# A change to a kernel

A Trainium2 kernel in raw Bass. Each change is traced through the code before it is run; then its result is given, and at the end why.

## The kernel

This version passes the check below. Parts that the changes do not touch are left out, as marked.

~~~python
from contextlib import ExitStack
import math
import numpy as np
import concourse.bass as bass
from concourse import mybir
F32 = mybir.dt.float32
BF16 = mybir.dt.bfloat16
F16 = mybir.dt.float16
U16 = mybir.dt.uint16
ALU = mybir.AluOpType
ACT = mybir.ActivationFunctionType
AX = mybir.AxisListType
P = 128
B, L, C = 4, 512, 128
TPB = L // P
TPL = B * TPB
LN_EPS = 1e-5
XW = L + 8
# ... lines 19 to 25 stand in the diff
INNER = HEADS * DH
PAIRS = HEADS // 2
WIN = 32
WPT = P // WIN
FF = int(C * 4 * 2 / 3)
FCH = -(-FF // P)
BIAS = 2 * FF + FCH * P
FFN_COLS = BIAS + 2 * FCH + 3
# ... lines 34 to 39 stand in the diff
STEPS_ALL = QUARTERS + 9
def alibi_attention(nc, args, state, first_weights):
    x, eye, wqkvT, woT, bo, q_const, k_const, relu_const, slope_const = args
    x_shift, x1_tok, ident, identb, halfneg, eps = state
    with ExitStack() as ctx:
        def sb(name, shape, dt=F32):
            return ctx.enter_context(nc.sbuf_tensor(name, shape, dt))
        def sem(name):
            return ctx.enter_context(nc.semaphore(name))
        w_sb = sb("a_w", [P, 3 * C])
# ... lines 50 to 53 left out
        qT = sb("a_qT", [AROWS, AH, L], BF16)
        kT = sb("a_kT", [AROWS, AH, L], BF16)
        q_tok = sb("a_q_tok", [P, TPB, AH, 64], BF16)
        k_tok = sb("a_k_tok", [P, TPB, AH, 64], BF16)
        qkv = sb("a_qkv", [P, TPL, 3 * C])
        factor = sb("a_factor", [P, 3])
        scaled = sb("a_scaled", [P, 2, TPB, C])
        rest = sb("a_rest", [P, 2, TPB, C])
        v_ext = sb("a_v_ext", [P, TPB, AH, 32])
        xT = sb("a_xT", [P, 2, TPB, P])
        negmax = sb("a_negmax", [P, TPB, 4])
        m_rest = sb("a_m_rest", [P, TPB, 4])
        m_tok = sb("a_m_tok", [P, TPB, 3, 4], BF16)
        mT = sb("a_mT", [12, L], BF16)
        prob = sb("a_prob", [P, 2, 4, L])
        oT = sb("a_oT", [P, L])
# ... lines 70 to 72 left out
        total = sb("a_total", [P, TPB, P])
        stats = sb("a_stats", [P, TPB, 6])
        mv = sb("a_mv", [P, TPB, 2])
        rstd = sb("a_rstd", [P, TPB])
        x1 = sb("a_x1", [P, TPB, P])
        max_bank = [ctx.enter_context(nc.psum_tensor(f"a_max{i}", [P, L], F32)) for i in range(2)]
# ... lines 79 to 85 stand in the diff
            sem, ["a_turnq_mm", "a_turnk_mm", "a_qT_ok", "a_kT_ok", "a_p1_mm", "a_max_ok", "a_m_ok", "a_m_mm",
                  "a_mT_ok", "a_mrow_ok"])
        sT_mm, exp_ok, o_mm, oT_ok, back_mm, rden_ok, o_ok, oc_mm, oc_ok, y_mm = map(
            sem, ["a_sT_mm", "a_exp_ok", "a_o_mm", "a_oT_ok", "a_back_mm", "a_rden_ok", "a_o_ok", "a_oc_mm", "a_oc_ok",
                  "a_y_mm"])
# ... lines 91 to 116 stand in the diff
            sp.dma_start(kT[64:AROWS].bitcast(U16), k_const).then_inc(loaded, 16)
# ... lines 118 to 186 stand in the diff
                last.then_inc(back_mm, 1)
            def project(b):
                if b:
                    pe.wait_ge(xT_ok, b)
                for t in range(TPB):
                    last = pe.matmul(misc[:, t, :], x1_tok[:, b * TPB + t, :], ident[:], start=True, stop=True,
                                     is_transpose=True)
                last.then_inc(xT_mm, 1)
                pe.wait_ge(xT_ok, b + 1)
                if b:
                    pe.wait_ge(qkv_ok, 2 * b)
# ... lines 198 to 288 stand in the diff
                return act.activation(out, in_, ACT.Copy)
            def turned_x(b):
                act.wait_ge(xT_mm, b + 1)
                if b > 1:
                    act.wait_ge(qkv_mm, b - 1)
                copy(xT[:, b % 2], misc[:]).then_inc(xT_ok, 1)
# ... lines 295 to 334 stand in the diff
            pool.memset(halfneg[:], -0.5)
            pool.memset(eps[:], LN_EPS)
            pool.memset(factor[:, 0:1], float(AD) ** -0.5)
            pool.memset(factor[:, 1:3], 1.0)
# ... lines 339 to 498 stand in the diff
    return to, wqkv[layer][:, at:at + INNER // 2].rearrange("p (q d) -> p q d", d=DH)
def fold_values(nc, wqkv, wo, wv_in, wo_in, loaded, wvo, ident):
    with ExitStack() as ctx:
        wvT = ctx.enter_context(nc.sbuf_tensor("wvT", [P, 2, PAIRS, P], F32))
        turned = ctx.enter_context(nc.psum_tensor("v_turned", [P, PAIRS, P], F32))
        folded = [ctx.enter_context(nc.psum_tensor(f"v_folded{a}", [P, PAIRS, P], F32)) for a in range(2)]
        turn_mm, wvT_ok, fold_mm, even_ok, odd_ok = (
            ctx.enter_context(nc.semaphore(n)) for n in ("v_turn_mm", "wvT_ok", "fold_mm", "wvo_even_ok", "wvo_odd_ok"))
# ... lines 507 to 517 left out
            def turn(l):
                pe.wait_ge(loaded[l % STAGED], 48 * (l // STAGED + 1))
                if l:
                    pe.wait_ge(wvT_ok, l)
                for p in range(PAIRS):
                    last = pe.matmul(turned[:, p, :], wv_in[:, l % STAGED, p * P:(p + 1) * P], ident[:], start=True, stop=True, is_transpose=True)
                last.then_inc(turn_mm, 1)
# ... lines 525 to 538 left out
        def _(act):
            for l in range(DEPTH):
# ... lines 541 to 544 left out
                if l:
                    act.wait_ge(fold_mm, l)
                    act.activation(wvo[:, l - 1, 0:HEADS:2, :], folded[0][:], ACT.Copy).then_inc(even_ok, 1)
            act.wait_ge(fold_mm, DEPTH)
            act.activation(wvo[:, DEPTH - 1, 0:HEADS:2, :], folded[0][:], ACT.Copy).then_inc(even_ok, 1)
        @block.vector
        def _(dve):
            for l in range(DEPTH):
                dve.wait_ge(fold_mm, l + 1)
                dve.tensor_copy(wvo[:, l, 1:HEADS:2, :], folded[1][:]).then_inc(odd_ok, 1)
def projection_block(wqk, wqkv, layer, part, half):
    to = wqk[:, layer % 2, part, half, :].rearrange("p (h d) -> p h d", d=DH // 2)
# ... lines 557 to 565 stand in the diff
        def ps(name, shape):
            return ctx.enter_context(nc.psum_tensor(name, shape, F32))
        def sem(name):
            return ctx.enter_context(nc.semaphore(name))
# ... lines 570 to 578 stand in the diff
        sumk = sb("sumk", [P, L])
        sumq = sb("sumq", [P, L])
        rk = sb("rk", [P, L])
        rq = sb("rq", [P, 2, TPB * GH])
        rq_sum = sb("rq_sum", [P, TPB * GH])
# ... lines 584 to 593 left out
        prob = sb("prob", [P, 2, TPB * GH, 2 * WIN])
# ... lines 595 to 604 left out
        xnT = sb("xnT", [P, L])
        hid = sb("hid", [P, FCH, L])
        bank_a = ps("bank_a", [P, 2, L])
# ... lines 608 to 614 stand in the diff
            sem, ["xk_mm", "xt_mm", "xnT_mm", "gate_mm", "lin_mm", "ff_mm"])
        sqk_ok, sqq_ok, lnk_ok, rk_ok, lnq_ok, rq_ok, exp_ok, z01_ok, z23_ok, xk_ok, xnT_ok, gelu_ok = map(
            sem, ["sqk_ok", "sqq_ok", "lnk_ok", "rk_ok", "lnq_ok", "rq_ok", "exp_ok", "z01_ok", "z23_ok", "xk_ok",
                  "xnT_ok", "gelu_ok"])
        sqk0_ok, sqq0_ok, pk2_ok, pq2_ok = map(sem, ["sqk0_ok", "sqq0_ok", "pk2_ok", "pq2_ok"])
        pk_ok, pq_ok, floor_ok, den_ok, rden_ok, pT_ok, mask_ok, max_ok, floorq_ok, lower_ok = map(
            sem, ["pk_ok", "pq_ok", "floor_ok", "den_ok", "rden_ok", "pT_ok", "mask_ok", "max_ok", "floorq_ok", "lower_ok"])
        xa_ok, xf_ok, bn_ok, mv_ok, xn_ok, hid_ok = map(sem, ["xa_ok", "xf_ok", "bn_ok", "mv_ok", "xn_ok", "hid_ok"])
        sumk_ok, sumq_ok, rotk_ok, kfin_ok, qfin_ok, pn_ok, eps_ok, rstd_ok = map(
            sem, ["sumk_ok", "sumq_ok", "rotk_ok", "kfin_ok", "qfin_ok", "pn_ok", "eps_ok", "rstd_ok"])
        kpad_in, qpair_in, prev_in = sem("kpad_in"), sem("qpair_in"), sem("prev_in")
        def after(eng, s, n, each=1):
# ... lines 627 to 638 left out
        def cols(u, lo=0, hi=P, shift=0):
            at = (u % B) * XW + shift
            return x_shift[lo:hi, at:at + L]
        def tile_cols(u, t):
            at = (u % B) * XW + t * P
            return x_shift[:, at:at + P]
# ... lines 645 to 659 stand in the diff
                        sp.dma_start(*projection_block(wqk_sb, wqkv, layer, part, half)).then_inc(qk_loaded, 16)
            def step(s):
                n = s
                layer, left = divmod(s - 4 * B - LAG_FF - 2, 16)
                if left == 0 and 0 <= layer < DEPTH - 1:
                    after(sp, xf_ok, B * layer + B - 1)
                    sp.dma_start(ffn_sb[:], ffn[layer + 1]).then_inc(ffn_loaded, 16)
                if quarter(n):
                    after(sp, qfin_ok, n)
                    after(sp, s_mm, n - 1)
                    for p in range(2):
                        for half in range(2):
                            sp.dma_start(qpair[64 * half:64 * half + 64, p, :],
                                         qfin[64 * p:64 * p + 64, half, :]).then_inc(qpair_in, 16)
                    after(sp, kfin_ok, n)
                    for hh in range(GH):
                        p, e = hh // 2, hh % 2
                        for half in range(2):
                            to = 64 * half + 32 * e
                            sp.dma_start(kpad[to:to + 32, p, e, WIN:WIN + L],
                                         kfin[32 * hh:32 * hh + 32, half, :]).then_inc(kpad_in, 16)
                u = rows_at(s)
                if u is not None:
                    after(sp, xk_ok, u)
                    after(sp, z_mm, 4 * (u - 2) + 3)
                    sp.dma_start(xk_prev[WIN:P, u % 2], xk_own[0:P - WIN, u % 2]).then_inc(prev_in, 16)
                    sp.dma_start(xk_prev[0:WIN, u % 2, 1:TPB], xk_own[P - WIN:P, u % 2, 0:TPB - 1]).then_inc(prev_in, 16)
                layer, left = divmod(s, 16)
                if left == 2 and layer + 1 < DEPTH:
                    after(sp, q_mm, 16 * layer - 1)
                    load_projection(layer + 1)
# ... lines 691 to 713 left out
            def project_out(n):
                u, g = divmod(n, GROUPS)
                for hh in range(GH):
                    last = pe.matmul(bank_y[:].rearrange("p (t w q) -> p t w q", w=WPT, q=WIN),
                                     wvo[:, layer_of(u), GH * g + hh, :],
                                     zT[:, n % 2, :, :, hh, :].rearrange("p w t q -> p t w q"),
                                     start=(g == 0 and hh == 0), stop=(g == GROUPS - 1 and hh == GH - 1),
                                     skip_group_check=True)
                last.then_inc(y_mm, 1)
            def scores(n):
                for t in range(TPB):
                    for p in range(2):
                        for w in range(WPT):
                            at = t * P + w * WIN
                            c = (t % 2) * 2 * P + p * P
                            last = pe.matmul(bank_z[WIN * w:WIN * w + WIN, t // 2, c:c + P],
                                             qpair[:, p, at:at + WIN],
                                             kpad[:, p, :, at:at + 2 * WIN], start=True, stop=True,
                                             skip_group_check=True)
                last.then_inc(s_mm, 1)
# ... lines 734 to 737 left out
            def turn(out, tiles, mm):
                for t in range(TPB):
                    last = pe.matmul(out[:, t * P:(t + 1) * P], tiles(t), ident[:], start=True, stop=True,
                                     is_transpose=True)
                last.then_inc(mm, 1)
# ... lines 743 to 825 left out
            def copy(out, in_):
                return act.activation(out, in_, ACT.Copy)
# ... lines 828 to 1048 left out
        def sb(name, shape, dt=F32):
            return ctx.enter_context(nc.sbuf_tensor(name, shape, dt))
        def sem(name):
            return ctx.enter_context(nc.semaphore(name))
        feat = sb("feat", [P, TPB, P])
        total = sb("total", [P, TPB, P])
# ... lines 1055 to 1058 left out
        turned = ctx.enter_context(nc.psum_tensor("f_turned", [P, TPB, P], F32))
        feat_ok, turn_mm, sum_ok, bn_ok, mv_ok, eps_ok, rstd_ok, y_ok, stored = map(
            sem, ["feat_ok", "turn_mm", "sum_ok", "f_bn_ok", "f_mv_ok", "f_eps_ok", "f_rstd_ok", "f_y_ok", "stored"])
# ... lines 1062 to 1118 left out
    half = np.arange(0, DH, 2, dtype=np.float32)
# ... lines 1120 to 1127 left out
    rows = np.stack([cos * scale, sin * scale, cos * inv, sin * inv]).astype(np.float32)
# ... lines 1129 to 1132 left out
    ok = (j >= i) & (j <= i + WIN)
# ... lines 1134 to 1139 left out
        part = (a.astype(np.float32).view(np.uint32) & np.uint32(0xFFFF0000)).view(np.float32)
# ... lines 1141 to 1155 left out
        for part in three_parts(slope * inside):
# ... lines 1157 to 1160 left out
        for part in three_parts(np.broadcast_to(slope, (AH, L))):
# ... lines 1162 to 1168 left out
    high = value.astype(np.float16)
# ... lines 1170 to 1172 left out
def attention_then_local_layers(nc, A, out):
    with ExitStack() as ctx:
        def sb(name, shape, dt=F32):
            return ctx.enter_context(nc.sbuf_tensor(name, shape, dt))
        ident = sb("ident", [P, P])
        identb = sb("identb", [P, P], BF16)
        halfneg = sb("halfneg", [P, HEADS])
        eps = sb("eps", [P, TPB])
        wqk_sb = sb("wqk_sb", [P, 2, 2, 2, INNER // 2])
        ffn_sb = sb("ffn_sb", [P, FFN_COLS])
# ... lines 1183 to 1185 left out
        qk_loaded, ffn_loaded = (ctx.enter_context(nc.semaphore(n)) for n in ("qk_loaded", "ffn_loaded"))
        vo_loaded = [ctx.enter_context(nc.semaphore(f"vo{k}_loaded")) for k in range(STAGED)]
        first_weights = []
        for k in range(STAGED):
            first_weights += [(*value_half(wv_in, k, A["wqkv"], k, a), vo_loaded[k]) for a in range(2)]
            first_weights += [(wo_in[:, k], A["wo"][k], vo_loaded[k])]
        for part in range(2):
# ... lines 1193 to 1198 stand in the diff
                             A["relu_const"], A["slope_const"]), (x_shift, x1_tok, ident, identb, halfneg, eps),
                        first_weights)
# ... lines 1201 to 1208 stand in the diff
        return np.concatenate([a[:, DH // 2:], a[:, :DH // 2]], -1)
    a = {"x": i["L0_attn_q"]}
    a["a_wqkv"] = np.concatenate([i[n].T for n in ("L0_attn_Wq", "L0_attn_Wk", "L0_attn_Wv")], 1)
    a["a_wo"] = i["L0_attn_Wo"].T
    a["a_bo"] = i["L0_attn_bo"].reshape(1, C)
    wqkv = i["L0_ffn_Wqkv"]
# ... lines 1215 to 1222 left out
    columns = [i[n][:, :, None] for n in ("L0_ffn_b2", "L0_ffn_ln_g", "L0_ffn_ln_b")]
# ... lines 1224 to 1236 left out
    A = {n[3:]: nc.dram_tensor(n, v.shape, mybir.dt.from_np(v.dtype), kind="ExternalInput").ap()
         for n, v in arrays.items()}
# ... lines 1239 to 1242 left out
~~~

## The check

Each version is built for the chip and then run in the instruction-level simulator with its race detector on. The run must end, and the outputs must be finite and agree with the reference within bounds. A version can fail by a data race, a semaphore race, a deadlock, NaN or inf, wrong values, a read of memory that it has not written, or a refusal by the build. The simulator fills memory that was never written with NaN and refuses most reads of bytes that still belong to an earlier tile.

## Change 1, to the kernel above

~~~diff
--- before.py
+++ after.py
@@ -19,7 +19,6 @@
 AH, AD = 16, 8
 AROWS = 64 + 36
 SLOPE_PARTS = [1 if (h + 1) * 8 % AH == 0 else 2 for h in range(AH)]
-STEPS = 4 * 3
 DEPTH = 6
 TILES = DEPTH * TPL
 HEADS, DH = 16, 64
@@ -34,6 +33,7 @@
 STAGED = 3
 GH = 4
 GROUPS = HEADS // GH
+AG = B * 4
 UNITS = DEPTH * B
 QUARTERS = UNITS * GROUPS
 LAG_FF = 7
@@ -79,7 +79,8 @@
         sT_bank = ctx.enter_context(nc.psum_tensor("a_sT", [P, 4, L], F32))
         o_bank = ctx.enter_context(nc.psum_tensor("a_o", [P, L], F32))
         misc = ctx.enter_context(nc.psum_tensor("a_misc", [P, TPB, P], F32))
-        loaded, boot, k_zero, step_ok = sem("a_loaded"), sem("a_boot"), sem("a_k_zero"), sem("a_step_ok")
+        rows_in, loaded = sem("a_rows_in"), sem("a_loaded")
+        boot, k_zero, step_ok = sem("a_boot"), sem("a_k_zero"), sem("a_step_ok")
         xT_mm, xT_ok, qkv_mm, qkv_ok, v_ok, split_ok, cut_ok, chain = map(
             sem, ["a_xT_mm", "a_xT_ok", "a_qkv_mm", "a_qkv_ok", "a_v_ok", "a_split_ok", "a_cut_ok", "a_chain"])
         turnq_mm, turnk_mm, qT_ok, kT_ok, p1_mm, max_ok, m_ok, m_mm, mT_ok, mrow_ok = map(
@@ -91,26 +92,17 @@
         sum_ok, res_ok, bn_ok, mv_ok, eps_ok, rstd_ok, x1_ok, x1T_mm, xw_ok = map(
             sem, ["a_sum_ok", "a_res_ok", "a_bn_ok", "a_mv_ok", "a_eps_ok", "a_rstd_ok", "a_x1_ok", "a_x1T_mm",
                   "a_xw_ok"])
-        def upto(eng, s, b, per_batch, count):
-            n = b * per_batch + count
-            if isinstance(n, int) and n <= 0:
-                return
-            eng.wait_ge(s, n)
-        def run(batch, eng, tail):
-            batch(0, False, True)
-            with eng.Fori(1, B - 1) as b:
-                batch(b, True, True)
-            batch(B - 1, True, False)
-            if tail is not None:
-                tail(B - 1)
+        def upto(eng, s, n):
+            if n > 0:
+                eng.wait_ge(s, n)
         def rows(b):
-            return x1_tok[:, bass.ds(b * TPB, TPB), :]
+            return x1_tok[:, b * TPB:(b + 1) * TPB, :]
         block = ctx.enter_context(nc.Block())
         @block.sync
         def _(sp):
-            sp.dma_start(ident[:], eye).then_inc(loaded, 16)
-            sp.dma_start(x1_tok[:], x.rearrange("b (t p) c -> p (b t) c", p=P)).then_inc(loaded, 16)
-            sp.dma_start(w_sb[:], wqkvT).then_inc(loaded, 16)
+            sp.dma_start(ident[:], eye).then_inc(rows_in, 16)
+            sp.dma_start(x1_tok[:], x.rearrange("b (t p) c -> p (b t) c", p=P)).then_inc(rows_in, 16)
+            sp.dma_start(w_sb[:], wqkvT).then_inc(rows_in, 16)
             sp.dma_start(wo_sb[:], woT).then_inc(loaded, 16)
             sp.dma_start(bo_sb[:], bo.broadcast_to([P, C])).then_inc(loaded, 16)
             sp.dma_start(qT[64:AROWS].bitcast(U16), q_const).then_inc(loaded, 16)
@@ -118,69 +110,85 @@
             sp.dma_start(relu_sb[:].bitcast(U16), relu_const).then_inc(loaded, 16)
             sp.dma_start(slope_sb[:].bitcast(U16), slope_const).then_inc(loaded, 16)
             for to, weights, arrived in first_weights:
-                sp.dma_start(to, weights).then_inc(arrived, 16)
-            def batch(b, behind, ahead):
-                for g in range(4):
-                    upto(sp, mT_ok, b, 4, g + 1)
-                    for piece in range(3):
-                        sp.dma_start(qT[48 + piece:49 + piece, 4 * g:4 * g + 4, :], mT[4 * piece:4 * piece + 4, :]
-                                     ).then_inc(mrow_ok, 16)
-            run(batch, sp, None)
-            sp.wait_ge(mrow_ok, B * 4 * 3 * 16)
+                sp.dma_start(to, weights, allow_slow_non_contiguous=True).then_inc(arrived, 16)
+            for G in range(AG):
+                g = G % 4
+                upto(sp, mT_ok, G + 1)
+                for piece in range(3):
+                    sp.dma_start(qT[48 + piece:49 + piece, 4 * g:4 * g + 4, :], mT[4 * piece:4 * piece + 4, :]
+                                 ).then_inc(mrow_ok, 16)
+            sp.wait_ge(mrow_ok, AG * 3 * 16)
         @block.tensor
         def _(pe):
-            def first_pass(b, g, units):
+            def first_pass(G, units):
+                upto(pe, qT_ok, turned[0])
+                upto(pe, kT_ok, turned[0])
                 for unit in units:
-                    i, h, u = unit // 4, 4 * g + unit % 4, 16 * g + unit
-                    upto(pe, max_ok, b, 64, u - 1)
+                    i, h, u = unit // 4, 4 * (G % 4) + unit % 4, 16 * G + unit
+                    upto(pe, max_ok, u - 1)
                     out = max_bank[u % 2]
                     pe.matmul(out[:], qT[:, h, i * P:(i + 1) * P], kT[:, h, :], start=True, stop=True)
                     for piece in range(SLOPE_PARTS[h]):
                         last = pe.matmul(out[:, i * P:(i + 1) * P], relu_sb[:, 0, :], slope_sb[:, h, piece, :],
                                          start=False, stop=True, skip_group_check=True)
                     last.then_inc(p1_mm, 1)
-            def turn_maxima(b, g):
-                upto(pe, m_ok, b, 4, g + 1)
-                if g == 0:
-                    upto(pe, sum_ok, b, 1, 0)
-                elif g == 1:
-                    upto(pe, mT_ok, b, 4, 1)
-                    upto(pe, xw_ok, b, 1, 0)
-                else:
-                    upto(pe, o_ok, b, 4, g - 1)
+                    issued[0] = u + 1
+            def turn(G):
+                if G % 4 == 0:
+                    upto(pe, split_ok, 2 if G == 0 else 4 + 2 * (G // 4))
+                if G == 1:
+                    upto(pe, split_ok, 4)
+                upto(pe, max_ok, issued[0])
+                for tok, bank, mm, ok in ((q_tok, max_bank[0], turnq_mm, qT_ok), (k_tok, max_bank[1], turnk_mm, kT_ok)):
+                    upto(pe, ok, G)
+                    for k in range(2):
+                        p = 2 * (G % 4) + k
+                        for t in range(TPB):
+                            last = pe.matmul(bank[:].bitcast(BF16)[:, (4 * k + t) * P:(4 * k + t + 1) * P],
+                                             tok[:, t, 2 * p:2 * p + 2, :].rearrange("p h n -> p (h n)"), identb[:],
+                                             start=True, stop=True, is_transpose=True)
+                    last.then_inc(mm, 1)
+                turned[0] = G + 1
+            def turn_maxima(G):
+                b = G // 4
+                upto(pe, m_ok, G + 1)
+                upto(pe, o_ok, G - 1)
+                if G % 4 == 1:
+                    upto(pe, sum_ok, b)
+                if G % 4 == 2:
+                    upto(pe, xw_ok, b)
                 for t in range(TPB):
                     last = pe.matmul(misc[0:12, 0:2, :].bitcast(BF16).rearrange("p a n -> p (a n)")[
                         :, t * P:(t + 1) * P],
                         m_tok[:, t].rearrange("p a h -> p (a h)"), identb[:], start=True, stop=True,
                         is_transpose=True)
                 last.then_inc(m_mm, 1)
-            def scores(b, g, j, half):
+            def scores(G, j, half):
                 if j == 0 and half == 0:
-                    pe.wait_ge(mrow_ok, (b * 4 + g + 1) * 48)
-                u = 8 * g + 2 * j + half
-                upto(pe, exp_ok, b, 32, u - 1)
+                    pe.wait_ge(mrow_ok, (G + 1) * 48)
+                upto(pe, exp_ok, 8 * G + 2 * j + half - 1)
                 for n in range(2):
-                    h = 4 * g + 2 * half + n
+                    h = 4 * (G % 4) + 2 * half + n
                     out = sT_bank[:, 2 * half + n, :]
                     pe.matmul(out, kT[:, h, j * P:(j + 1) * P], qT[:, h, :], start=True, stop=True)
                     for piece in range(SLOPE_PARTS[h]):
                         last = pe.matmul(out[:, j * P:(j + 1) * P], relu_sb[:, 1, :], slope_sb[:, h, piece, :],
                                          start=False, stop=True, skip_group_check=True)
                 last.then_inc(sT_mm, 1)
-            def weigh(b, g, j):
-                upto(pe, exp_ok, b, 32, 8 * g + 2 * j + 2)
+            def weigh(G, j):
+                upto(pe, exp_ok, 8 * G + 2 * j + 2)
                 if j == 0:
-                    upto(pe, oT_ok, b, 4, g)
+                    upto(pe, oT_ok, G)
+                    upto(pe, v_ok, G // 4 + 1)
                 for n in range(4):
-                    last = pe.matmul(o_bank[32 * n:32 * n + 32, :], v_ext[:, j, 4 * g + n, :],
+                    last = pe.matmul(o_bank[32 * n:32 * n + 32, :], v_ext[:, j, 4 * (G % 4) + n, :],
                                      prob[:, j % 2, n, :], start=(j == 0), stop=(j == TPB - 1),
                                      skip_group_check=True)
                 last.then_inc(o_mm, 1)
-            def turn_back(b, g):
-                upto(pe, oT_ok, b, 4, g + 1)
-                upto(pe, mT_ok, b, 4, g + 2 if g < 3 else 4)
-                if g == 3:
-                    upto(pe, o_ok, b, 4, 3)
+            def turn_back(G):
+                upto(pe, oT_ok, G + 1)
+                upto(pe, mT_ok, min(G + 2, AG))
+                upto(pe, o_ok, G)
                 for t in range(TPB):
                     last = pe.matmul(misc[:, t, :], oT[:, t * P:(t + 1) * P], ident[:], start=True, stop=True,
                                      is_transpose=True)
@@ -198,91 +206,70 @@
                 for t in range(TPB):
                     last = pe.matmul(sT_bank[:, t, 0:3 * C], xT[:, b % 2, t, :], w_sb[:], start=True, stop=True)
                 last.then_inc(qkv_mm, 1)
-            def turn(b, n):
-                if n == 0:
-                    upto(pe, split_ok, b, 2, 2)
-                    upto(pe, max_ok, b, 64, 0)
-                for tok, bank, mm, ok in ((q_tok, max_bank[0], turnq_mm, qT_ok), (k_tok, max_bank[1], turnk_mm, kT_ok)):
-                    upto(pe, ok, b, 4, n)
-                    for k in range(2):
-                        p = 2 * n + k
-                        for t in range(TPB):
-                            last = pe.matmul(bank[:].bitcast(BF16)[:, (4 * k + t) * P:(4 * k + t + 1) * P],
-                                             tok[:, t, 2 * p:2 * p + 2, :].rearrange("p h n -> p (h n)"), identb[:],
-                                             start=True, stop=True, is_transpose=True)
-                    last.then_inc(mm, 1)
             def turn_outputs(b):
-                upto(pe, o_ok, b, 4, 4)
+                upto(pe, o_ok, 4 * b + 4)
                 for t in range(TPB):
                     last = pe.matmul(misc[:, t, :], o_tok[:, t].rearrange("p h d -> p (h d)"), ident[:],
                                      start=True, stop=True, is_transpose=True)
                 last.then_inc(oc_mm, 1)
             def project_out(b):
-                upto(pe, oc_ok, b, 1, 1)
+                upto(pe, oc_ok, b + 1)
                 for t in range(TPB):
                     last = pe.matmul(misc[:, t, :], ocT[:, t, :], wo_sb[:], start=True, stop=True)
                 last.then_inc(y_mm, 1)
             def turn_x1(b):
-                upto(pe, x1_ok, b, 1, 1)
-                upto(pe, sum_ok, b, 1, 1)
+                upto(pe, x1_ok, b + 1)
+                upto(pe, sum_ok, b + 1)
+                upto(pe, o_ok, min(4 * b + 5, AG))
                 for t in range(TPB):
                     last = pe.matmul(misc[:, t, :], x1[:, t, :], ident[:], start=True, stop=True, is_transpose=True)
                 last.then_inc(x1T_mm, 1)
-            def tail(b):
-                turn_back(b, 3)
-                turn_outputs(b)
-                project_out(b)
-                turn_x1(b)
-            def batch(b, behind, ahead):
-                if not behind:
-                    pe.wait_ge(qkv_ok, 2 * B)
-                    for n in range(4):
-                        turn(b, n)
-                upto(pe, qT_ok, b, 4, 4)
-                upto(pe, kT_ok, b, 4, 4)
-                first_pass(b, 0, range(4))
-                if behind:
-                    turn_back(b - 1, 3)
-                first_pass(b, 0, range(4, 8))
-                if behind:
-                    turn_outputs(b - 1)
-                first_pass(b, 0, range(8, 12))
-                if behind:
-                    project_out(b - 1)
-                first_pass(b, 0, range(12, 16))
-                turn_maxima(b, 0)
-                first_pass(b, 1, range(4))
-                for half in range(2):
-                    scores(b, 0, 0, half)
-                if behind:
-                    upto(pe, mT_ok, b, 4, 1)
-                    turn_x1(b - 1)
-                for g in range(4):
-                    for j in range(3):
-                        for half in range(2):
-                            if g < 3:
-                                first_pass(b, g + 1, range(4 * j + 4 + 2 * half, 4 * j + 6 + 2 * half))
-                            scores(b, g, j + 1, half)
-                        if g == 3 and ahead:
-                            turn(b + 1, j)
-                        weigh(b, g, j)
-                        if j == 0 and g:
-                            turn_back(b, g - 1)
-                    if g < 3:
-                        turn_maxima(b, g + 1)
-                    if g < 2:
-                        first_pass(b, g + 2, range(4))
-                    if g == 3 and ahead:
-                        turn(b + 1, 3)
-                    weigh(b, g, 3)
-                    if g < 3:
-                        for half in range(2):
-                            scores(b, g + 1, 0, half)
-            pe.wait_ge(loaded, 16 * 9)
+            def group(G):
+                b, g = divmod(G, 4)
+                for j in range(3):
+                    for half in range(2):
+                        if G + 1 < AG:
+                            first_pass(G + 1, range(4 * j + 4 + 2 * half, 4 * j + 6 + 2 * half))
+                        if j == 1 and half == 1 and G + 2 < AG:
+                            turn(G + 2)
+                        scores(G, j + 1, half)
+                    weigh(G, j)
+                    if j == 0 and G:
+                        turn_back(G - 1)
+                    if j == 1 and g == 0 and b:
+                        turn_outputs(b - 1)
+                    if j == 1 and g == 1 and b:
+                        turn_x1(b - 1)
+                    if j == 2 and g == 0 and b:
+                        project_out(b - 1)
+                if G + 1 < AG:
+                    turn_maxima(G + 1)
+                if G + 2 < AG:
+                    first_pass(G + 2, range(4))
+                weigh(G, 3)
+                if G + 1 < AG:
+                    for half in range(2):
+                        scores(G + 1, 0, half)
+            issued, turned = [0], [0]
+            pe.wait_ge(rows_in, 16 * 3)
             pe.wait_ge(boot, 4)
             for b in range(B):
                 project(b)
-            run(batch, pe, tail)
+            pe.wait_ge(loaded, 16 * 6)
+            pe.wait_ge(qkv_ok, 2 * B)
+            turn(0)
+            first_pass(0, range(16))
+            turn_maxima(0)
+            turn(1)
+            first_pass(1, range(4))
+            for half in range(2):
+                scores(0, 0, half)
+            for G in range(AG):
+                group(G)
+            turn_back(AG - 1)
+            turn_outputs(B - 1)
+            project_out(B - 1)
+            turn_x1(B - 1)
         @block.scalar
         def _(act):
             def copy(out, in_):
@@ -295,40 +282,44 @@
             def projections(b):
                 act.wait_ge(qkv_mm, b + 1)
                 copy(qkv[:, b * TPB:b * TPB + 2, :], sT_bank[:, 0:2, 0:3 * C]).then_inc(qkv_ok, 1)
-            def tail(b):
-                upto(act, oc_mm, b, 1, 1)
-                upto(act, y_mm, b, 1, 0)
+            def turned_outputs(b):
+                upto(act, oc_mm, b + 1)
+                upto(act, y_mm, b)
                 copy(ocT[:], misc[:]).then_inc(oc_ok, 1)
-            def batch(b, behind, ahead):
-                if behind:
-                    tail(b - 1)
-                upto(act, o_mm, b, 16, 0)
-                copy(v_ext[:, :, :, 0:AD], qkv[:, bass.ds(b * TPB, TPB), 2 * C:3 * C].rearrange(
+            def values(b):
+                upto(act, o_mm, 16 * b)
+                copy(v_ext[:, :, :, 0:AD], qkv[:, b * TPB:(b + 1) * TPB, 2 * C:3 * C].rearrange(
                     "p t (h d) -> p t h d", d=AD)).then_inc(v_ok, 1)
-                upto(act, m_mm, b, 4, 1)
-                copy(mT[:], turned_maxima).then_inc(mT_ok, 1)
-                for g in range(4):
-                    for j in range(TPB):
-                        for half in range(2):
-                            u = 8 * g + 2 * j + half
-                            upto(act, sT_mm, b, 32, u + 1)
-                            upto(act, o_mm, b, 16, 4 * g + j - 1)
-                            act.activation(prob[:, j % 2, 2 * half:2 * half + 2, :],
-                                           sT_bank[:, 2 * half:2 * half + 2, :], ACT.Exp).then_inc(exp_ok, 1)
-                    if g < 3:
-                        upto(act, m_mm, b, 4, g + 2)
-                        copy(mT[:], turned_maxima).then_inc(mT_ok, 1)
-                    upto(act, o_mm, b, 16, 4 * g + 4)
-                    upto(act, back_mm, b, 4, g)
-                    copy(oT[:], o_bank[:]).then_inc(oT_ok, 1)
-            turned_maxima = misc[0:12, 0:2, :].bitcast(BF16).rearrange("p a n -> p (a n)")
-            act.wait_ge(loaded, 16 * 9)
+            def maxima_rows(G):
+                upto(act, m_mm, G + 1)
+                copy(mT[:], misc[0:12, 0:2, :].bitcast(BF16).rearrange("p a n -> p (a n)")).then_inc(mT_ok, 1)
+            def group(G):
+                b, g = divmod(G, 4)
+                for j in range(TPB):
+                    for half in range(2):
+                        upto(act, sT_mm, 8 * G + 2 * j + half + 1)
+                        upto(act, o_mm, 4 * G + j - 1)
+                        act.activation(prob[:, j % 2, 2 * half:2 * half + 2, :],
+                                       sT_bank[:, 2 * half:2 * half + 2, :], ACT.Exp).then_inc(exp_ok, 1)
+                    if j == 0 and g == 0 and b:
+                        values(b)
+                    if j == 2 and g == 0 and b:
+                        turned_outputs(b - 1)
+                if G + 1 < AG:
+                    maxima_rows(G + 1)
+                upto(act, o_mm, 4 * G + 4)
+                upto(act, back_mm, G)
+                copy(oT[:], o_bank[:]).then_inc(oT_ok, 1)
             act.wait_ge(boot, 4)
             for b in range(B):
                 turned_x(b)
                 projections(b)
             act.wait_ge(qkv_ok, 2 * B)
-            run(batch, act, tail)
+            values(0)
+            maxima_rows(0)
+            for G in range(AG):
+                group(G)
+            turned_outputs(B - 1)
         @block.gpsimd
         def _(pool):
             pool.memset(x_shift[:], 0.0)
@@ -339,160 +330,174 @@
             pool.memset(v_ext[:].rearrange("p t h n -> p (t h n)"), 0.0).then_inc(chain, 1)
             pool.wait_ge(chain, 1)
             pool.memset(v_ext[:, :, :, AD:AD + 1], 1.0).then_inc(boot, 1)
-            def times(out, in_, n):
-                ones = factor[:, n:n + 1].unsqueeze(2).unsqueeze(3).broadcast_to([P, TPB, AH, AD])
-                return pool.tensor_tensor(out, in_, ones, ALU.mult)
-            def split(b, part, tok, slots):
+            cuts = [0]
+            def cut(instruction):
+                instruction.then_inc(cut_ok, 1)
+                cuts[0] += 1
+                return cuts[0]
+            def split(b, part, tok, slots, lo, hi):
                 def heads(ap):
-                    return ap.rearrange("p t (h d) -> p t h d", d=AD)
+                    return ap.rearrange("p t (h d) -> p t h d", d=AD)[:, :, lo:hi, :]
                 def place(n):
-                    return tok[:, :, :, n * AD:(n + 1) * AD]
+                    return tok[:, :, lo:hi, n * AD:(n + 1) * AD]
+                def times(out, in_, n):
+                    ones = factor[:, n:n + 1].unsqueeze(2).unsqueeze(3).broadcast_to([P, TPB, hi - lo, AD])
+                    return pool.tensor_tensor(out, in_, ones, ALU.mult)
                 high, mid, low = slots
                 whole, left = heads(scaled[:, part]), heads(rest[:, part])
-                times(whole, heads(qkv[:, bass.ds(b * TPB, TPB), part * C:(part + 1) * C]), part).then_inc(cut_ok, 1)
-                upto(pool, cut_ok, b, 8, 4 * part + 1)
-                times(place(high[0]), whole, 2).then_inc(cut_ok, 1)
-                upto(pool, cut_ok, b, 8, 4 * part + 2)
-                pool.tensor_tensor(left, whole, place(high[0]), ALU.subtract).then_inc(cut_ok, 1)
-                upto(pool, cut_ok, b, 8, 4 * part + 3)
-                times(place(mid[0]), left, 2).then_inc(cut_ok, 1)
+                done = cut(times(whole, heads(qkv[:, b * TPB:(b + 1) * TPB, part * C:(part + 1) * C]), part))
+                upto(pool, cut_ok, done)
+                done = cut(times(place(high[0]), whole, 2))
+                upto(pool, cut_ok, done)
+                done = cut(pool.tensor_tensor(left, whole, place(high[0]), ALU.subtract))
+                upto(pool, cut_ok, done)
+                done = cut(times(place(mid[0]), left, 2))
                 for again in high[1:]:
                     times(place(again), whole, 2)
                 for again in mid[1:]:
                     times(place(again), left, 2)
-                upto(pool, cut_ok, b, 8, 4 * part + 4)
+                upto(pool, cut_ok, done)
                 pool.tensor_tensor(place(low[0]), left, place(mid[0]), ALU.subtract).then_inc(split_ok, 1)
-            def tail(b):
-                upto(pool, mv_ok, b, 1, 1)
-                upto(pool, x1_ok, b, 1, 0)
+            def split_heads(b, lo, hi):
+                upto(pool, turnk_mm, 4 * b)
+                split(b, 0, q_tok, ((0, 1, 4), (2, 3), (5,)), lo, hi)
+                split(b, 1, k_tok, ((0, 2, 5), (1, 3), (4,)), lo, hi)
+            def inverse_deviation(b):
+                upto(pool, mv_ok, b + 1)
+                upto(pool, x1_ok, b)
                 pool.tensor_tensor(rstd[:], mv[:, :, 1], eps[:, 0:TPB], ALU.add).then_inc(eps_ok, 1)
-                upto(pool, eps_ok, b, 1, 1)
+                upto(pool, eps_ok, b + 1)
                 pool.tensor_tensor(rstd[:], rstd[:], halfneg[:, 0:TPB], ALU.pow).then_inc(rstd_ok, 1)
-            def batch(b, behind, ahead):
-                upto(pool, qkv_ok, b, 0 if behind else 2, 2 * B if behind else 2)
-                upto(pool, turnk_mm, b, 4, 0)
-                split(b, 0, q_tok, ((0, 1, 4), (2, 3), (5,)))
-                split(b, 1, k_tok, ((0, 2, 5), (1, 3), (4,)))
-                if behind:
-                    tail(b - 1)
             pool.wait_ge(boot, 4)
-            run(batch, pool, tail)
+            pool.wait_ge(qkv_ok, 2)
+            split_heads(0, 0, 4)
+            split_heads(0, 4, AH)
+            pool.wait_ge(qkv_ok, 2 * B)
+            split_heads(1, 0, AH)
+            for b in range(B):
+                inverse_deviation(b)
+                if b + 2 < B:
+                    split_heads(b + 2, 0, AH)
         @block.vector
         def _(dve):
-            def maxima(b, g, units):
+            steps = [0]
+            def step(instruction):
+                instruction.then_inc(step_ok, 1)
+                steps[0] += 1
+                return steps[0]
+            def maxima(G, units):
                 for unit in units:
-                    u = 16 * g + unit
-                    upto(dve, p1_mm, b, 64, u + 1)
+                    u = 16 * G + unit
+                    upto(dve, p1_mm, u + 1)
                     if unit == 0:
-                        upto(dve, m_ok, b, 4, g)
+                        upto(dve, m_ok, G)
                     dve.tensor_reduce(negmax[:, unit // 4, unit % 4:unit % 4 + 1], max_bank[u % 2][:], AX.X, ALU.max,
                                       negate=True).then_inc(max_ok, 1)
-            def split_maxima(b, g):
-                upto(dve, max_ok, b, 64, 16 * g + 16)
-                upto(dve, m_mm, b, 4, g)
-                n = 3 * g
-                dve.tensor_copy(m_tok[:, :, 0, :], negmax[:]).then_inc(step_ok, 1)
-                upto(dve, step_ok, b, STEPS, n + 1)
-                dve.tensor_tensor(m_rest[:], negmax[:], m_tok[:, :, 0, :], ALU.subtract).then_inc(step_ok, 1)
-                upto(dve, step_ok, b, STEPS, n + 2)
-                dve.tensor_copy(m_tok[:, :, 1, :], m_rest[:]).then_inc(step_ok, 1)
-                upto(dve, step_ok, b, STEPS, n + 3)
+            def split_maxima(G):
+                upto(dve, max_ok, 16 * G + 16)
+                upto(dve, m_mm, G)
+                upto(dve, step_ok, step(dve.tensor_copy(m_tok[:, :, 0, :], negmax[:])))
+                upto(dve, step_ok, step(dve.tensor_tensor(m_rest[:], negmax[:], m_tok[:, :, 0, :], ALU.subtract)))
+                upto(dve, step_ok, step(dve.tensor_copy(m_tok[:, :, 1, :], m_rest[:])))
                 dve.tensor_tensor(m_tok[:, :, 2, :], m_rest[:], m_tok[:, :, 1, :], ALU.subtract).then_inc(m_ok, 1)
-            def divide(b, g):
-                upto(dve, back_mm, b, 4, g + 1)
-                upto(dve, o_ok, b, 4, g)
+            def divide(G):
+                g = G % 4
+                upto(dve, back_mm, G + 1)
+                upto(dve, o_ok, G)
                 src = misc[:].rearrange("p t (h n) -> p t h n", n=32)
                 dve.reciprocal(rden[:], src[:, :, :, AD]).then_inc(rden_ok, 1)
-                upto(dve, rden_ok, b, 4, g + 1)
+                upto(dve, rden_ok, G + 1)
                 if g == 0:
-                    upto(dve, oc_mm, b, 1, 0)
+                    upto(dve, oc_mm, G // 4)
                 dve.tensor_tensor(o_tok[:, :, 4 * g:4 * g + 4, :], src[:, :, :, 0:AD],
                                   rden[:].unsqueeze(3).broadcast_to([P, TPB, 4, AD]), ALU.mult).then_inc(o_ok, 1)
             def projections(b):
                 dve.wait_ge(qkv_mm, b + 1)
                 dve.tensor_copy(qkv[:, b * TPB + 2:(b + 1) * TPB, :], sT_bank[:, 2:4, 0:3 * C]).then_inc(qkv_ok, 1)
-            def turned(b, n):
+            def turned(G):
+                n = G % 4
                 for turned_to, bank, mm, ok in ((qT, max_bank[0], turnq_mm, qT_ok), (kT, max_bank[1], turnk_mm, kT_ok)):
-                    upto(dve, mm, b, 4, n + 1)
+                    upto(dve, mm, G + 1)
                     for a in range(2):
                         src = bank[64 * a:64 * a + 64, :].bitcast(BF16).rearrange("p (k l) -> p k l", k=2)
                         last = dve.tensor_copy(turned_to[0:64, 4 * n + a:4 * n + a + 3:2, :], src)
                     last.then_inc(ok, 1)
+            def add_rows(b):
+                upto(dve, y_mm, b + 1)
+                upto(dve, x1_ok, b)
+                dve.tensor_tensor(total[:], misc[:], rows(b), ALU.add).then_inc(sum_ok, 1)
             def statistics(b):
-                upto(dve, y_mm, b, 1, 1)
-                dve.tensor_tensor(total[:], misc[:], rows(b), ALU.add).then_inc(sum_ok, 1)
-                upto(dve, sum_ok, b, 1, 1)
+                upto(dve, sum_ok, b + 1)
                 dve.tensor_tensor(total[:], total[:], bo_sb[:].unsqueeze(1).broadcast_to([P, TPB, C]),
                                   ALU.add).then_inc(res_ok, 1)
-                upto(dve, res_ok, b, 1, 1)
-                upto(dve, rstd_ok, b, 1, 0)
+                upto(dve, res_ok, b + 1)
+                upto(dve, rstd_ok, b)
                 for t in range(TPB):
                     last = dve.bn_stats(stats[:, t, :], total[:, t, :])
                 last.then_inc(bn_ok, 1)
-                dve.wait_ge(boot, 4)
-                upto(dve, bn_ok, b, 1, 1)
+                upto(dve, bn_ok, b + 1)
                 for t in range(TPB):
                     last = dve.bn_aggr(mv[:, t, :], stats[:, t, :])
                 last.then_inc(mv_ok, 1)
             def normalize(b):
-                upto(dve, rstd_ok, b, 1, 1)
-                upto(dve, x1T_mm, b, 1, 0)
+                upto(dve, rstd_ok, b + 1)
+                upto(dve, x1T_mm, b)
                 for t in range(TPB):
                     last = dve.tensor_scalar(x1[:, t, :], total[:, t, :], mv[:, t, 0:1], rstd[:, t:t + 1],
                                              ALU.subtract, ALU.mult)
                 last.then_inc(x1_ok, 1)
-                upto(dve, x1_ok, b, 1, 1)
+                upto(dve, x1_ok, b + 1)
                 dve.tensor_scalar(rows(b), x1[:], 1.0, None, ALU.mult)
             def shifted(b):
-                upto(dve, x1T_mm, b, 1, 1)
+                upto(dve, x1T_mm, b + 1)
                 flat = misc[:].rearrange("p t n -> p (t n)")
-                dve.tensor_copy(x_shift[0:64, bass.ds(b * XW, L)], flat[0:64])
-                dve.tensor_copy(x_shift[64:P, bass.ds(b * XW + 1, L)], flat[64:P]).then_inc(xw_ok, 1)
+                dve.tensor_copy(x_shift[0:64, b * XW:b * XW + L], flat[0:64])
+                dve.tensor_copy(x_shift[64:P, b * XW + 1:b * XW + 1 + L], flat[64:P]).then_inc(xw_ok, 1)
+            def group(G):
+                b, g = divmod(G, 4)
+                for j in range(3):
+                    if G + 1 < AG:
+                        maxima(G + 1, range(4 * j + 4, 4 * j + 8))
+                    if j == 0 and G:
+                        divide(G - 1)
+                    if j == 0 and g == 1 and b:
+                        normalize(b - 1)
+                    if j == 1 and G + 2 < AG:
+                        turned(G + 2)
+                    if j == 2 and g == 1 and b:
+                        shifted(b - 1)
+                    if j == 2 and g == 0 and b:
+                        add_rows(b - 1)
+                if G + 1 < AG:
+                    split_maxima(G + 1)
+                if g == 0 and b:
+                    statistics(b - 1)
+                if G + 2 < AG:
+                    maxima(G + 2, range(4))
             def tail(b):
-                divide(b, 3)
+                divide(4 * b + 3)
+                add_rows(b)
                 statistics(b)
                 normalize(b)
                 shifted(b)
-            def batch(b, behind, ahead):
-                if not behind:
-                    for n in range(4):
-                        turned(b, n)
-                maxima(b, 0, range(4))
-                if behind:
-                    divide(b - 1, 3)
-                maxima(b, 0, range(4, 12))
-                if behind:
-                    statistics(b - 1)
-                maxima(b, 0, range(12, 16))
-                split_maxima(b, 0)
-                if behind:
-                    normalize(b - 1)
-                maxima(b, 1, range(4))
-                if behind:
-                    shifted(b - 1)
-                for g in range(4):
-                    for j in range(3):
-                        if g < 3:
-                            maxima(b, g + 1, range(4 * j + 4, 4 * j + 8))
-                        if g == 3 and ahead:
-                            turned(b + 1, j)
-                        if j == 0 and g:
-                            divide(b, g - 1)
-                    if g < 3:
-                        split_maxima(b, g + 1)
-                    if g < 2:
-                        maxima(b, g + 2, range(4))
-                    if g == 3 and ahead:
-                        turned(b + 1, 3)
             dve.memset(q_tok[:].rearrange("p t h n -> p (t h n)"), 0.0).then_inc(boot, 1)
             dve.memset(k_tok[:].rearrange("p t h n -> p (t h n)"), 0.0).then_inc(k_zero, 1)
             dve.wait_ge(k_zero, 1)
             dve.memset(k_tok[:, :, :, 48:51], 1.0).then_inc(boot, 1)
-            dve.wait_ge(loaded, 16 * 9)
+            dve.wait_ge(rows_in, 16 * 3)
             dve.tensor_copy(identb[:], ident[:]).then_inc(boot, 1)
             for b in range(B):
                 projections(b)
-            run(batch, dve, tail)
+            dve.wait_ge(loaded, 16 * 6)
+            dve.wait_ge(boot, 4)
+            turned(0)
+            maxima(0, range(16))
+            split_maxima(0)
+            turned(1)
+            maxima(1, range(4))
+            for G in range(AG):
+                group(G)
+            tail(B - 1)
 def value_half(wv_in, k, wqkv, layer, a):
     to = wv_in[:, k].rearrange("p (q a d) -> p a q d", a=2, d=DH)[:, a]
     at = 2 * INNER + a * (INNER // 2)
@@ -557,9 +562,9 @@
     columns = wqkv[layer][:, part * INNER:(part + 1) * INNER].rearrange("p (h g d) -> p g h d", g=2, d=DH // 2)
     return to, columns[:, half]
 def local_layers(nc, args, state, held):
-    (wqkv, ffn, qk_scales, rot_base, masks) = args
+    wqkv, ffn = args
     x_shift, ident, halfneg, eps = state
-    (wqk_sb, wvo, ffn_sb), (qk_loaded, ffn_loaded) = held
+    (wqk_sb, wvo, ffn_sb, scale_sb, rot_sb, mask_sb), (qk_loaded, ffn_loaded, const_in) = held
     with ExitStack() as ctx:
         def sb(name, shape, dt=F32):
             return ctx.enter_context(nc.sbuf_tensor(name, shape, dt))
@@ -570,9 +575,6 @@
         w1_sb, w2_sb = ffn_sb[:, 0:2 * FF], ffn_sb[:, 2 * FF:2 * FF + FCH * P]
         b_lin, b_gate = (ffn_sb[:, BIAS + FCH * k:BIAS + FCH * (k + 1)] for k in range(2))
         b2_sb, ln_g, ln_b = (ffn_sb[:, BIAS + 2 * FCH + k:BIAS + 2 * FCH + k + 1] for k in range(3))
-        scale_sb = sb("scale_sb", [P, 4, DEPTH])
-        rot_sb = sb("rot_sb", [P, 4, L])
-        mask_sb = sb("mask_sb", [P, 8, 2 * WIN])
         same_head = sb("same_head", [P, P])
         pick_head = sb("pick_head", [P, GH])
         sq = sb("sq", [P, 2, L])
@@ -608,7 +610,7 @@
         bank_z = ps("bank_z", [P, WPT, L])
         bank_y = ps("bank_y", [P, L])
         bank_f = ps("bank_f", [P, L])
-        const_in, const_ok, prev_zero, kpad_zero = map(sem, ["const_in", "const_ok", "prev_zero", "kpad_zero"])
+        const_ok, prev_zero, kpad_zero = map(sem, ["const_ok", "prev_zero", "kpad_zero"])
         k_mm, q_mm, sumk_mm, sumq_mm, s_mm, z_mm, y_mm = map(
             sem, ["k_mm", "q_mm", "sumk_mm", "sumq_mm", "s_mm", "z_mm", "y_mm"])
         xk_mm, xt_mm, xnT_mm, gate_mm, lin_mm, ff_mm = map(
@@ -645,15 +647,6 @@
         block = ctx.enter_context(nc.Block())
         @block.sync
         def _(sp):
-            for hh in range(GH):
-                for part in range(2):
-                    for half in range(2):
-                        at = 2 * part * DH + half * (DH // 2)
-                        sp.dma_start(scale_sb[32 * hh:32 * hh + 32, 2 * part + half, :],
-                                     qk_scales.rearrange("a (l n) -> (a n) l", l=DEPTH)[at:at + DH // 2], allow_slow_non_contiguous=True
-                                     ).then_inc(const_in, 16)
-            sp.dma_start(rot_sb[:], rot_base).then_inc(const_in, 16)
-            sp.dma_start(mask_sb[:], masks).then_inc(const_in, 16)
             def load_projection(layer):
                 for part in range(2):
                     for half in range(2):
@@ -1193,6 +1186,16 @@
             for half in range(2):
                 first_weights += [(*projection_block(wqk_sb, A["wqkv"], 0, part, half), qk_loaded)]
         first_weights += [(ffn_sb[:], A["ffn"][0], ffn_loaded)]
+        scale_sb = sb("scale_sb", [P, 4, DEPTH])
+        rot_sb = sb("rot_sb", [P, 4, L])
+        mask_sb = sb("mask_sb", [P, 8, 2 * WIN])
+        const_in = ctx.enter_context(nc.semaphore("const_in"))
+        for hh in range(GH):
+            for row in range(4):
+                columns = A["scales"].rearrange("a (l n) -> (a n) l", l=DEPTH)
+                at = 2 * (row // 2) * DH + (row % 2) * (DH // 2)
+                first_weights += [(scale_sb[32 * hh:32 * hh + 32, row, :], columns[at:at + DH // 2], const_in)]
+        first_weights += [(rot_sb[:], A["rot"], const_in), (mask_sb[:], A["masks"], const_in)]
         x_shift = sb("x_shift", [P, B * XW])
         x1_tok = sb("x1_tok", [P, TPL, P])
         alibi_attention(nc, (A["x"], A["eye"], A["a_wqkv"], A["a_wo"], A["a_bo"], A["q_const"], A["k_const"],
@@ -1201,8 +1204,9 @@
         wvo = sb("wvo", [P, DEPTH, HEADS, P])
         fold_values(nc, A["wqkv"], A["wo"], wv_in, wo_in, vo_loaded, wvo, ident)
         staging.close()
-        local_layers(nc, (A["wqkv"], A["ffn"], A["scales"], A["rot"], A["masks"]),
-                     (x_shift, ident, halfneg, eps), ((wqk_sb, wvo, ffn_sb), (qk_loaded, ffn_loaded)))
+        local_layers(nc, (A["wqkv"], A["ffn"]),
+                     (x_shift, ident, halfneg, eps), ((wqk_sb, wvo, ffn_sb, scale_sb, rot_sb, mask_sb),
+                                                      (qk_loaded, ffn_loaded, const_in)))
         last_norm(nc, out, x_shift, x1_tok, ident, halfneg, eps)
 def laid_out(i):
     def swapped(a):
~~~

### Trace

1. Hunks in order.
 - `STEPS` goes; `AG = B * 4` = 16 global groups.
 - `loaded` splits into `rows_in` (3 DMAs) and `loaded` (6).
 - `upto` takes absolute counts, and the `Fori` over batches is unrolled.
 - SP: first-weight DMAs gain `allow_slow_non_contiguous`; the `mT` to `qT[48:51]` DMAs run over G.
 - PE: `turn` of `q_tok`/`k_tok` through `max_bank` now happens per group inside `group(G)`; the waits guarding `misc` change.
 - ACT: `values`, `maxima_rows` and `turned_outputs` move; the `loaded` wait goes.
 - Pool: splits take head ranges and use counted `cut_ok`; batch 0 is split in two.
 - DVE: `turned`, `add_rows`, `statistics`, `normalize` and `shifted` move.
 - `scale_sb`, `rot_sb`, `mask_sb` and `const_in` move outward, loaded through `first_weights`.

2. Load counts. `rows_in` covers ident, x1_tok and w_sb: 48. `loaded` covers wo, bo, qT const, kT const, relu and slope: 96. PE waits 48 before `project` and 96 before `turn(0)`. DVE waits 48 before `identb` and 96 before any read of `bo_sb`. ACT reads none of the six. Both thresholds equal their whole totals, so no partial mix of DMAs can meet them.

3. Pool splits. `qkv_ok >= 2` could be suspected of being met by two ACT increments. PE waits `qkv_ok, 2 * b` before batch 1's projection, so ACT's second increment needs both of the first two. `split_ok` is 2 after heads 0..3, 4 after batch 0, then 6, 8, 10. `turn` waits 2 at G=0, 4 at G=1, and `4 + 2 * (G // 4)` = 6, 8, 10 at G=4, 8, 12. While PE reads heads 0..3, Pool writes heads 4..15: disjoint bytes. `split_heads(1)` waits `turnk_mm` 4, which `turn(3)` gives in group 1. The `cut_ok` waits always name the last cut issued.

4. `max_bank` and the turns. In group G, PE issues first-pass units 4..11 of G+1, then `turn(G + 2)` after `max_ok >= 16(G+1)+12`. DVE runs `maxima` 4..8, `maxima` 8..12, then `turned(G + 2)`, the same order. Units 12..15 start with `upto(pe, qT_ok, turned[0])` and the kT twin, now G+3, so neither bank is overwritten before DVE has read it. First trip: `turn(0)`, 16 units, `turn(1)` at `max_ok` 16, then units 16..19. Last: `turn(15)` in group 13; later groups skip it on both engines.

5. `qT` rows 48..50. `turned(G+2)` writes rows 0..63 of heads last used by group G-2, zeroing the old maxima. Could a DMA or score read still be active? `scores(G-2,0,0)` waited `mrow_ok` for those DMAs, and all its scores precede the turn on PE, whose matmuls the Trainium skill's TensorE page says complete in program order. DVE waits on that turn. New maxima rows for G+2 come after `mT_ok` G+3, hence after every first-pass read. DMAs for neighbouring groups write other heads.

6. `mT`. `maxima_rows(G)` overwrites the source of group G-1's DMAs. It waits `m_mm` G+1; PE issues that after `scores(G-1,0,0)`, which waited `mrow_ok` 48G. Ordered.

7. `misc`, group by group. Does `turn_maxima(1)` lack the old `mT_ok` wait? PE has passed `scores(0,0,0)`, needing `mrow_ok` 48, whose DMAs follow `mT_ok` 1. Closed transitively.
 For G=4: `turn_maxima(4)` waits `o_ok` 3 (divide(2) finished reading). `turn_back(3)` waits `mT_ok` 5. `turn_outputs(0)` waits `o_ok` 4. `project_out(0)` waits `oc_ok` 1. `turn_maxima(5)` waits `sum_ok` 1. In group 5 `turn_back(4)` waits `mT_ok` 6. `turn_x1(0)` waits `x1_ok` 1, `sum_ok` 1, `o_ok` 5. `turn_maxima(6)` waits `xw_ok` 1. Every writer waits on the preceding reader.
 The tail uses `min(17, 16)` and `mT_ok` 16, both reached.

8. Deadlock test at G=4. ACT does exps 33 and 34, then `values(1)` with `o_mm` 16, given by `weigh(3,3)`; `weigh(4,0)` wants `v_ok` 2 and gets it. PE `turn_back(3)` frees `divide(3)`. PE's turn at j=1 waits only on DVE: its maxima and, by `qT_ok`/`kT_ok`, its earlier `turned`. `turned_outputs(0)` follows exps up to 38 and needs `oc_mm` 1, issued at j=1. PE `scores(4,3,0)` needs `exp_ok` 37, `weigh(4,2)` 38, both before ACT's wait. `project_out(0)` then gives `y_mm` 1 to `add_rows(0)`. `split_maxima(5)` follows and frees `turn_maxima(5)`. `normalize(0)` in group 5 needs `rstd_ok` 1; Pool has only `split_heads(1)` ahead of it, already satisfiable. `split_heads(2)` needs `turnk_mm` 8 (group 5) and feeds `turn(8)` in group 6. `split_heads(3)` needs 12 (group 9) for `turn(12)` in group 10. No cycle.

9. Other buffers. `prob[j%2]` waits `o_mm` 4G+j-1. `sT_bank` waits exp u-1, which covers the earlier use of the same half. `o_bank` waits `oT_ok` G; `oT` waits `back_mm` G. `v_ext` is rewritten only after `o_mm` 16b. `o_tok` quarter 0 waits `oc_mm` b. `total` waits `x1_ok` b, `mv` waits `rstd_ok` b, `rstd` waits `x1_ok` b, and `x1` waits `x1T_mm` b. `negmax` waits `m_ok`, `m_tok` waits `m_mm`.

10. Constants. DMAs number 16+2 = 18, as before. `at = 2 * (row // 2) * DH + (row % 2) * 32` matches the old part/half formula for row 0..3. The wait on `const_in` is left out, but the total of 288 is unchanged and the buffers outlive both phases. The fresh buffers have no earlier owner.

11. Space. The three tensors add 96+8192+2048 = 10336 bytes per partition during attention. Printed attention buffers plus those left out (inferred shapes) come to about 133.5 KB; outer ones with the addition, staging taken as 24576, about 73 KB. That is near 206.5 KB against about 212,800 bytes. The staging shapes are left out, so the total is not exact; inferred, it fits. In the local phase the live total does not change.

12. Weighing. No fault emerged. The riskiest access is the interleaved turn into `max_bank` and `qT`, closed by `upto(pe, max_ok, issued[0])` and the `qT_ok`/`kT_ok` waits in `first_pass`. The residual risk is the SBUF total during attention. The forecast is a pass.

Verdict before the run: it passes the check (chance of passing: 83 in 100).

### Result

The version passed the check.

## Why change 1 passed

A near version failed with a data race:

~~~text
PsumBankConflict: PSUM bank conflict (core 0): PE WRITE(a_misc) and the earlier DVE READ(a_misc) both use PSUM bank 7, partitions 0-31, and nothing orders them: the earlier instruction is DVE instruction #473 and engine PE is only synchronized with DVE instructions through #471.
Prior Instruction I-4607 : DVE TensorTensor wait:S[a_rden_ok]>=15 out=[dt.float32@a_o_tok_set+64:[[512, 128], [128, 4], [1, 32]]] in=[dt.float32@a_misc_set:[[512, 128], [32, 16], [1, 8]], dt.float32@a_rden_set:[[16, 128], [1, 16], [0, 8]]] op=AluOpType.mult  update:S[a_o_ok]++1
[cut]
~~~

From that version to this one:

~~~diff
--- before.py
+++ after.py
@@ -20,5 +20,4 @@
 AROWS = 64 + 36
 SLOPE_PARTS = [1 if (h + 1) * 8 % AH == 0 else 2 for h in range(AH)]
-STEPS = 4 * 3
 DEPTH = 6
 TILES = DEPTH * TPL
@@ -190,4 +189,5 @@
                 upto(pe, oT_ok, G + 1)
                 upto(pe, mT_ok, min(G + 2, AG))
+                upto(pe, o_ok, G)
                 for t in range(TPB):
                     last = pe.matmul(misc[:, t, :], oT[:, t * P:(t + 1) * P], ident[:], start=True, stop=True,
~~~

`a_misc` is one PSUM bank in which PE writes alternate with DVE and ACT reads. It could most easily break at the last group. For `turn_back(G)` with G up to 14, PE has already run `turn_maxima(G + 1)`, whose `upto(pe, o_ok, G - 1)`, called with G+1, waits `o_ok` G, so `divide(G - 1)` has finished reading. `if G + 1 < AG` drops that call at G = 15. In the tail, `turn_back(AG - 1)` waits `oT_ok` 16 and `min(G + 2, AG)` = 16 on `mT_ok`. Both are ACT signals and prove nothing about `divide(14)`. Only `upto(pe, o_ok, G)` in `turn_back`, here `o_ok` 15, makes PE wait for it.

The near version lacks that line. Its message names a PE write of `a_misc` against DVE I-4607, a multiply waiting `a_rden_ok` >= 15 and writing `a_o_tok_set+64`: quarter 2, hence `divide(14)`. The PE side is likely `turn_back(15)`; the message does not name that instruction. The deciding rule comes from the message: both use PSUM bank 7 and nothing orders them. The Trainium skill's PSUM page adds that such overlapping accesses raise a hardware error on trn2. The old code guarded this point with `if g == 3` and `upto(pe, o_ok, b, 4, 3)`.

The trace in hindsight. The forecast was right. Step 7 decided it, but only in part: it walked the `misc` hand-offs around G=4 and concluded "Every writer waits on the preceding reader". That is true, yet it never cited `upto(pe, o_ok, G)` in `turn_back`, the sole guard of `divide(14)` in the tail. There it recorded only that the `min(17, 16)` and `mT_ok` 16 thresholds are reached, which concerns deadlock, not order. Step 12 placed the main risk at `max_bank` instead. Step 11 rested on inferred shapes, and step 10 on a `const_in` wait that is left out. The pass settles the build's space doubt and the simulated ordering, not the chip.

To carry over. When a hand-off on a shared PSUM bank relies on a later group's call, trace the last group, where a bound such as `G + 1 < AG` removes that call, and check that the remaining waits name the actual last reader.
